# A change to a kernel

A Trainium2 kernel in raw Bass. Each change is traced through the code before it is run; then its result is given, and at the end why.

## The inputs

The reference program's inputs, by name, type and shape:

~~~text
L0_attn_x: float32 [8, 512, 128]
L0_attn_Wq: float32 [128, 128]
L0_attn_bq: float32 [128]
L0_attn_Wk: float32 [128, 128]
L0_attn_bk: float32 [128]
L0_attn_Wv: float32 [128, 128]
L0_attn_bv: float32 [128]
L0_attn_Wo: float32 [128, 128]
L0_attn_bo: float32 [128]
L0_ffn_W1: float32 [512, 128]
L0_ffn_b1: float32 [512]
L0_ffn_W2: float32 [128, 512]
L0_ffn_b2: float32 [128]
~~~

## The kernel

This version passes the check below. Parts that the changes do not touch are left out, as marked.

~~~python
import itertools
from contextlib import ExitStack
import numpy as np
import concourse.bass as bass
from concourse import mybir
ALU = mybir.AluOpType
ACT = mybir.ActivationFunctionType
AX_X = mybir.AxisListType.X
F32 = mybir.dt.float32
F32R = mybir.dt.float32r
F16 = mybir.dt.float16
BF16 = mybir.dt.bfloat16
P = 128
B, S, D = 8, 512, 128
H = 16
DH = D // H
F = 512
T = S // P
FT = F // P
QUAD = 4
NQ = H // QUAD
NPAIR = H // 2
PARTS = 2
PROD = PARTS * PARTS * DH
TILE_ROWS = 64
ROWS_EXP = TILE_ROWS
ROWS_MAX = ROWS_EXP - PARTS
STEPS = NPAIR * T
# ... lines 29 to 35 stand in the diff
ODD = 16
LN_EPS = 1e-5
Q_EPS = 1e-5
SCALE = float(DH) ** -0.5
STACK_LANDED = 16 * 4
ROWS_FILLED = 16 * 2
ROPE_STEPS = 5
SPLIT_STEPS = 2
FIRST_CONST_DMAS = 4
# ... lines 45 to 56 stand in the diff
    "e m out_T", "e m ffn1_stats@5 ffn1_up1", "e m", "e ffn1_up2 pv m", "e m ffn1_up3 pv max_T2", "e m", "e out m",
    "e m ffn1_down0", "e m ffn1_down1 attn_stats ffn2_stats", "e m", "e ffn1_down2 ffn1_down3 pv m", "e pv m",
    "e m max_T3 pv heads_copy0 ffn2_T", "e pv heads_T0 m", "e m ffn2_up0 pv ffn2_up1", "e m", "e v m", "e pv ffn2_up2 m",
# ... lines 60 to 70 left out
def work(b, n):
    found = []
    for word in PLANS[b][n].split():
        name, _, ahead = word.partition("@")
        name, part = (name[:-1], int(name[-1])) if name[-1].isdigit() else (name, 0)
        j = b + (int(ahead) if ahead else AHEAD.get(name.split("_")[0], 0))
# ... lines 77 to 83 stand in the diff
def first_ffn(part, j, banks):
    count = {"T": 1, "up": FT, "down": T}[part]
# ... lines 86 to 105 stand in the diff
END_FILL_SPLIT = 8
END_FILL_HIDDEN = 6
# ... lines 108 to 111 left out
        for use in work(*divmod(n, STEPS)):
# ... lines 113 to 118 left out
PLACE = {what: place for place, what in enumerate(SCORE_ORDER)}
def wait(engine, semaphore, value):
    if value > 0:
        engine.wait_ge(semaphore, value)
def macaron_layer(nc, x, w_qk, b_qk, wv, bv, wo, bo, w1, b1, w2, b2, ident, rope_cos, rope_sin, out):
    with ExitStack() as ctx:
        def sb(name, shape, dt=F32):
            return ctx.enter_context(nc.sbuf_tensor(name, shape, dt))
        def psum(name, shape, dt=F32):
            return ctx.enter_context(nc.psum_tensor(name, shape, dt))
        def sem(name):
            return ctx.enter_context(nc.semaphore(name))
        resid = sb("resid", [P, B * T, D])
        probs = sb("probs", [P, RING, QUAD, S])
        q_stack = sb("q_stack", [P, 2, NPAIR, S], F32R)
        k_stack = sb("k_stack", [P, 2, NPAIR, S], F32R)
# ... lines 135 to 140 left out
        w_proj = sb("w_proj", [P, 6, D])
        b1_col = sb("b1_col", [P, FT])
        bqk_col = sb("bqk_col", [P, 4])
# ... lines 144 to 146 left out
        ident_f = sb("ident_f", [P, P])
        ones_f = sb("ones_f", [P, P])
        cos_t = sb("cos_t", [P, S])
        sin_t = sb("sin_t", [P, S])
# ... lines 151 to 153 left out
        normed = {n: sb(f"normed_{n}", [P, T, D]) for n in ("ffn1", "attn", "ffn2")}
        stats = {n: sb(f"stats_{n}", [P, T, 6]) for n in normed}
        mean_var = {n: sb(f"mean_var_{n}", [P, T, 2]) for n in normed}
        var_eps = {n: sb(f"var_eps_{n}", [P, T]) for n in normed}
        rstd = {n: sb(f"rstd_{n}", [P, T]) for n in normed}
        xb = {n: sb(f"xb_{n}", [P, T, D]) for n in ("ffn1", "out", "ffn2")}
# ... lines 160 to 162 left out
        x_T = sb("x_T", [P, S])
        qk = {n: sb(f"{n}_32", [P, S]) for n in "qk"}
        qk_swap = {n: sb(f"{n}_swap", [P, S]) for n in "qk"}
        qk_parts = {n: sb(f"{n}_parts", [P, PARTS, S], F32R) for n in "qk"}
        rope_a = {n: sb(f"rope_a_{n}", [P, S]) for n in "qk"}
        rope_b = {n: sb(f"rope_b_{n}", [P, S]) for n in "qk"}
# ... lines 169 to 176 stand in the diff
        attn_out = sb("attn_out", [P, T, 2, NPAIR * DH])
        attn_T = sb("attn_T", [P, S])
        unit = psum("unit", [P, UNITS, 2, S])
        heads_acc = psum("heads_acc", [P, S])
        side = psum("side", [P, S])
        scratch = {n: nc.dram_tensor(f"{n}_scratch", [2, PARTS, PARTS, P, S], F32, kind="Internal").ap() for n in "qk"}
        s_x = [sem(f"x_landed_{j}") for j in range(B)]
        s_ident = sem("ident_landed")
# ... lines 185 to 187 left out
        s_const = sem("q_k_rope_consts_landed")
        s_late = sem("v_out_consts_landed")
# ... lines 190 to 192 left out
        s_rows_fill = [sem(f"stack_rows_filled_{k}") for k in ("even", "odd")]
        s_zeros = {n: sem(f"{n}_stack_slots_set_to_zero") for n in "qk"}
        s_v_fill = sem("v_heads_filled_with_constants")
# ... lines 196 to 202 left out
        s_stats = {n: sem(f"stats_done_{n}") for n in normed}
        s_var = {n: sem(f"var_ready_{n}") for n in normed}
        s_vareps = {n: sem(f"var_eps_ready_{n}") for n in normed}
        s_rstd = {n: sem(f"rstd_ready_{n}") for n in normed}
        s_normed = {n: sem(f"normed_{n}_ready") for n in normed}
        s_xb = {n: sem(f"xb_{n}_ready") for n in xb}
        s_T = {n: sem(f"normed_T_{n}_in_psum") for n in normed}
        s_hi = {n: sem(f"x_hi_{n}_ready") for n in ("ffn1", "ffn2")}
        s_lo = {n: sem(f"x_lo_{n}_ready") for n in ("ffn1", "ffn2")}
        s_up = {n: sem(f"up_{n}_in_psum") for n in ("ffn1", "ffn2")}
        s_hid = {n: sem(f"hidden_{n}_ready") for n in ("ffn1", "ffn2")}
        s_down = {n: sem(f"down_{n}_in_psum") for n in ("ffn1", "ffn2")}
        s_x1 = sem("x1_ready")
# ... lines 216 to 218 left out
        s_qk_psum = {n: sem(f"{n}_in_psum") for n in "qk"}
        s_qk = {n: sem(f"{n}_32_ready") for n in "qk"}
        s_swap = {n: sem(f"{n}_swap_landed") for n in "qk"}
        s_rope = {n: sem(f"{n}_rope_steps") for n in "qk"}
        s_first_psum = sem("first_q_k_projections_in_psum")
        s_first_rope = {n: sem(f"{n}_first_rope_steps") for n in "qk"}
        s_first_hi = {n: sem(f"{n}_first_hi_ready") for n in "qk"}
        s_first_lo = {n: sem(f"{n}_first_lo_ready") for n in "qk"}
        s_scratch = {n: sem(f"{n}_scratch_landed") for n in "qk"}
        s_stack_first = [sem(f"first_quads_landed_{k}") for k in ("even", "odd")]
        s_stack = [sem(f"stack_landed_{k}") for k in ("even", "odd")]
        s_v_psum = sem("v_in_psum")
        s_v = sem("v_heads_filled")
# ... lines 232 to 241 stand in the diff
        s_scoresT = sem("scores_T_in_psum")
        s_exp = sem("probs_ready")
# ... lines 244 to 273 left out
        def bank_of(b):
            if b == HEADS_BANK:
                return heads_acc[:]
            return side[:] if b == 0 else unit[:, UNITS - 1 - (b - 1) // 2, (b - 1) % 2, :]
        def tokens_of(b):
            return bank_of(b).rearrange("p (t d) -> p t d", t=T)
        def unit_of(use):
            return unit[:, use % UNITS, :, :]
        def unit_free(use):
            if use < UNITS:
                return None
            what, n = SCORE_ORDER[use - UNITS]
            return (s_max if what == "max" else s_exp), n + 1
# ... lines 287 to 294 stand in the diff
                return s_qk[name], index
            if name in ("q_first", "k_first"):
                return s_first_rope[name[0]], arg + 1
            if name in ("ffn1_up", "ffn2_up"):
                return s_hid[name[:4]], index * FT + (arg + 1)
            if name in ("ffn1_T", "ffn2_T"):
                return s_lo[name[:4]], index + 1
# ... lines 302 to 308 stand in the diff
        def end_up_bank(h, f):
            return bank_of(1 + 2 * h + f // 2)[:, f % 2 * (S // 2):(f % 2 + 1) * (S // 2)]
# ... lines 311 to 313 left out
        def ln_apply(engine, n, j):
            engine.wait_ge(s_rstd[n], j + 1)
            wait(engine, s_T[n], j)
            for t in range(T):
                engine.tensor_scalar(normed[n][:, t, :], resid[:, j * T + t, :], mean_var[n][:, t, 0:1],
                                     rstd[n][:, t:t + 1], ALU.subtract, ALU.mult).then_inc(s_normed[n], 1)
        def rotate_begin(engine, n, j):
# ... lines 321 to 327 stand in the diff
            done = (j - 1) * ROPE_STEPS
            engine.wait_ge(s_swap[n], j * 32)
            engine.tensor_tensor(rope_b[n][:], qk_swap[n][:], sin_t[:], ALU.mult).then_inc(s_rope[n], 1)
            engine.wait_ge(s_rope[n], done + 2)
            engine.tensor_tensor(rope_a[n][:], rope_a[n][:], rope_b[n][:], ALU.add).then_inc(s_rope[n], 1)
        def rope_parts(engine, n, j):
# ... lines 334 to 339 stand in the diff
                                 ALU.subtract).then_inc(s_rope[n], 1)
        def part_to_scratch(engine, n, j, c):
            to = scratch[n][j % 2, c, :, :, :] if n == "q" else scratch[n][j % 2, :, c, :, :]
            part = qk_parts[n][:, c, :].bitcast(F32).unsqueeze(1).to_broadcast([P, PARTS, S])
            engine.dma_start(to.rearrange("c p t -> p c t"), part).then_inc(s_scratch[n], 16)
        def rows_to_stack(engine, n, j, e, hs, landed):
            tile = q_stack if n == "q" else k_stack
            products = scratch[n][j % 2].rearrange("q k (d e h) t -> (q k d) e (h t)", d=DH, e=2)
            engine.dma_start(tile[64 * e:64 * e + PROD, j % 2, hs, :].bitcast(F32).rearrange("p h t -> p (h t)"),
                             products[:, e, hs.start * S:hs.stop * S]).then_inc(landed, 16)
        @block.sync
        def _(sp):
# ... lines 352 to 364 left out
            for n, w in enumerate((wv, wo)):
                sp.dma_start(w_proj[:, 4 + n, :], w).then_inc(s_late, 16)
            load_x(2)
            for j in range(3, B):
# ... lines 369 to 386 stand in the diff
                    part_to_scratch(sp, n, j, c)
            def stack(j, hs, landed):
                for n in "qk":
                    sp.wait_ge(s_scratch[n], (j + 1) * 16 * PARTS)
                if j == 1:
                    sp.wait_ge(s_zeros["q"], 2)
                wait(sp, s_scoresT, (j - 1) * STEPS)
                for e in range(2):
                    for n in "kq":
                        rows_to_stack(sp, n, j, e, hs, landed)
            def max_row(quad):
                g = quad % NQ
                sp.wait_ge(s_maxT, quad)
# ... lines 400 to 420 stand in the diff
                    max_row(1)
                    swap("q", 1)
                if on("values", b):
                    to_scratch("k", b + 1)
                if 0 < b < B:
                    max_row(b * NQ + 1)
# ... lines 427 to 451 left out
        def _(pe):
            def scores_of(k):
                if k >= ALL_STEPS:
                    return
# ... lines 456 to 465 stand in the diff
                for e in range(2):
                    part = slice(64 * e, 64 * e + ROWS_MAX)
                    mm = pe.matmul(to[:, e, :], q_stack[part, quad // NQ % 2, pair, t * P:(t + 1) * P],
                                   k_stack[part, quad // NQ % 2, pair, :],
                                   start=True, stop=True)
                mm.then_inc(s_scores, 1)
            def scores_T_of(n):
                quad, r = divmod(n, QSTEPS)
                pair = (quad % NQ) * 2 + r % 2
                kt = r // 2
# ... lines 476 to 482 stand in the diff
                to = unit_of(PLACE["exp", n])
                for e in range(2):
                    part = slice(64 * e, 64 * e + ROWS_EXP)
# ... lines 486 to 489 left out
            def values(burst):
                quad, kt = divmod(burst, T)
                b, g = divmod(quad, NQ)
# ... lines 493 to 499 stand in the diff
                for j in range(QUAD):
                    at = (kt * 2 + half) * QUAD + j
# ... lines 502 to 505 left out
            def side_work(use):
# ... lines 507 to 511 left out
                if held[b] is not None and not (name.endswith("_down") and arg):
                    pe.wait_ge(*bank_taken(*held[b]))
# ... lines 514 to 524 stand in the diff
                elif name == "heads_T":
                    pe.wait_ge(s_heads, index * 2 + arg + 1)
# ... lines 527 to 529 left out
                elif name == "out_T":
                    pe.wait_ge(s_attn, (index + 1) * 2)
                    for t in range(T):
# ... lines 533 to 548 stand in the diff
                    for t in range(T):
                        mm = pe.matmul(to[:, t * P:(t + 1) * P], lhs[:, t * P:(t + 1) * P], w_proj[:, w, :],
# ... lines 551 to 557 left out
                elif name.endswith("_down"):
                    if arg == 0:
                        pe.wait_ge(s_hid[which], (index + 1) * FT)
                    for n in range(FT):
                        mm = pe.matmul(to[:, arg * P:(arg + 1) * P], hidden[:, n, arg * P:(arg + 1) * P],
# ... lines 563 to 568 stand in the diff
                    pe.matmul(heads_acc[:, 0:2 * P], some[:, 0:P], some, start=True, stop=True)
            pe.wait_ge(s_ones, 1)
# ... lines 571 to 575 left out
            for use in PROLOGUE:
                if use[:3] == ("ffn1_up", 0, 0):
                    pe.wait_ge(s_wq, 1)
                if use[:3] == ("ffn1_down", 0, 0):
# ... lines 580 to 606 stand in the diff
                for use in work(*divmod(n, STEPS)):
                    if use[0] == "e":
                        scores_T_of(n)
                    elif use[0] == "m":
                        scores_of(next(maxima))
# ... lines 612 to 620 stand in the diff
                values(last_burst)
            pe.wait_ge(*bank_taken(*held[0]))
# ... lines 623 to 665 left out
        def _(act):
            def side_part(use):
                if use is None:
                    return
# ... lines 670 to 679 stand in the diff
                elif name == "attn_T":
                    act.wait_ge(s_T["attn"], index + 1)
                    act.activation(x_T[:], of, ACT.Copy).then_inc(s_xT, 1)
                elif name in ("ffn1_T", "ffn2_T"):
                    act.wait_ge(s_T[which], index + 1)
                    act.activation(x_hi[:], of, ACT.Copy).then_inc(s_hi[which], 1)
                elif name in ("q", "k"):
                    act.wait_ge(s_qk_psum[name], index)
                    wait(act, s_rope[name], (index - 1) * ROPE_STEPS)
                    n = "qk".index(name)
                    act.activation(qk[name][:], of, ACT.Identity, bias=bqk_col[:, n:n + 1]).then_inc(s_qk[name], 1)
                elif name.endswith("_up"):
                    act.wait_ge(s_up[which], index * FT + (arg + 1))
                    act.activation(hidden[:, arg, :], of, ACT.Relu, bias=b1_col[:, arg:arg + 1]).then_inc(s_hid[which], 1)
                elif name == "out_T":
                    act.wait_ge(s_outT_psum, index + 1)
                    act.activation(attn_T[:], of, ACT.Copy).then_inc(s_outT, 1)
            def exps(n):
# ... lines 698 to 701 left out
                act.activation(probs[:, burst % RING, 2 * pp:2 * pp + 2, :], unit_of(PLACE["exp", n]), ACT.Exp,
                               scale=SCALE).then_inc(s_exp, 1)
            def take_heads(half):
# ... lines 705 to 714 stand in the diff
            act.activation(hidden[:, 0, :], w1_raw[:], ACT.Abs, accum_out=abs_sum[:, 0:1]).then_inc(s_abs, 1)
            act.wait_ge(s_w2, 16)
            act.activation(hidden[:, 1, :], w2_raw[:].rearrange("p n d -> p (n d)"), ACT.Abs,
# ... lines 718 to 756 stand in the diff
            act.wait_ge(s_headsT, B * 2 - 1)
            for h, cols in enumerate(end_columns):
                act.activation(heads[:, cols], heads_acc[:, cols], ACT.Copy).then_inc(s_end_heads, 1)
# ... lines 760 to 774 left out
        def _(dve):
            def ln_stats(n, j):
                if n == "ffn1":
                    dve.wait_ge(s_x[j], 16)
                else:
                    dve.wait_ge(s_x1 if n == "attn" else s_x2, j + 1)
                for t in range(T):
                    dve.bn_stats(stats[n][:, t, :], resid[:, j * T + t, :]).then_inc(s_stats[n], 1)
                dve.wait_ge(s_stats[n], (j + 1) * T)
                wait(dve, s_normed[n], j * T)
                for t in range(T):
                    dve.bn_aggr(mean_var[n][:, t, :], stats[n][:, t, :]).then_inc(s_var[n], 1)
# ... lines 787 to 796 stand in the diff
                whole = maxima[:, quad % 2, :, :]
                dve.tensor_scalar(max_parts[:, :, 0, :], whole, 1.0, 0.0, ALU.mult, ALU.add).then_inc(s_split, 1)
# ... lines 799 to 815 left out
            def side_part(use):
# ... lines 817 to 841 left out
                elif name.endswith("_down") and arg == T - 1:
                    dve.wait_ge(s_down[which], index + 1)
                    dve.wait_ge(s_xb[which], index + 1)
                    dve.tensor_tensor(batch_rows(index), tokens_of(b), xb[which][:], ALU.add)\
                       .then_inc(s_x1 if which == "ffn1" else s_y, 1)
# ... lines 847 to 852 stand in the diff
            dve.tensor_scalar(thr[:, 0, :], side[:, 0:2], 1.0 / (F * D), Q_EPS, ALU.mult, ALU.add).then_inc(s_thr, 1)
# ... lines 854 to 870 left out
            dve.tensor_scalar(b2_half[:], rows[:, 2:3, :], 0.5, None, ALU.mult).then_inc(s_b2h, 1)
            ln_apply(dve, "ffn1", 1)
# ... lines 873 to 914 stand in the diff
                    else:
                        side_part(use)
# ... lines 917 to 959 left out
        def _(pool):
# ... lines 961 to 977 left out
            pool.wait_ge(s_v_fill, 1)
            pool.memset(v_heads[:].rearrange("p b h w -> p (b h) w")[:, :, DH:WIN:2 * ODD], 1.0).then_inc(s_v_fill, 1)
# ... lines 980 to 990 stand in the diff
            ln_rstd("ffn1", 3)
            ln_apply(pool, "ffn1", 3)
# ... lines 993 to 1069 left out
~~~

## The check

Each version is built for the chip and then run in the instruction-level simulator with its race detector on. The run must end, and the outputs must be finite and agree with the reference within bounds. A version can fail by a data race, a semaphore race, a deadlock, NaN or inf, wrong values, a read of memory that it has not written, or a refusal by the build. The simulator fills memory that was never written with NaN and refuses most reads of bytes that still belong to an earlier tile.

## Change 1, to the kernel above

~~~diff
--- before.py
+++ after.py
@@ -29,7 +29,7 @@
 QSTEPS = 2 * T
 ALL_STEPS = B * STEPS
 ALL_QUADS = B * NQ
-OPEN_MAX = 8
+OPEN_MAX = 6
 RING = 4
 UNITS = 3
 WIN = 48
@@ -45,12 +45,13 @@
 LATE_CONST_DMAS = 4
 AHEAD = {"ffn1": 4, "attn": 2, "k": 2, "q": 2, "v": 1, "out": -1, "ffn2": -1}
 FIRST = [
-    "e m fill1", "e m first_max_T1", "e m m fill2 attn_T@1", "e m m fill2 k@1", "e m m q@1", "e m m ffn1_T@3",
-    "e m pv m max_T1", "e m pv m ffn1_up0@3", "e m pv ffn1_up1@3", "e m pv ffn1_up2@3", "e m ffn1_up3@3",
-    "e m pv max_T2 ffn1_stats", "e m ffn1_down0@3 ffn1_down1@3", "e pv m ffn1_down2@3 ffn1_down3@3 ", "e m", "e pv m v",
-    "e m attn_stats ffn1_T", "e m pv", "e m heads_copy0 ffn1_up0", "e m max_T3 ffn1_stats@5", "e pv m ffn1_up1",
-    "e m heads_T0 pv", "e m ffn1_up2 ffn1_up3", "e m pv ffn1_down0", "e m ffn1_down1 ffn1_down2 ffn1_down3", "e m pv",
-    "e m max_T4", "e pv m attn_T", "e m k", "e pv m", "e m q", "e m pv",
+    "e m ffn1_T@2", "e m", "e m ffn1_up0@2 attn_stats@1", "e m ffn1_up1@2 first_rows1", "e m m ffn1_up2@2",
+    "e m m ffn1_up3@2 ffn1_stats@3", "e m pv m ffn1_down0@2 ffn1_down1@2", "e m pv m ffn1_down2@2 ffn1_down3@2 attn_T@1",
+    "e m pv m max_T1 k@1", "e m pv ffn1_T@3 m", "e m q@1 m", "e m pv m ffn1_up0@3", "e m max_T2 ffn1_stats ffn1_up1@3",
+    "e pv m ffn1_up2@3", "e m ffn1_up3@3", "e pv m v", "e m attn_stats ffn1_down0@3 ffn1_down1@3", "e m pv",
+    "e m heads_copy0 ffn1_down2@3 ffn1_down3@3 ", "e m max_T3 ffn1_stats@5 ffn1_T", "e pv m ffn1_up0",
+    "e m heads_T0 pv ffn1_up1", "e m ffn1_up2 ffn1_up3", "e m pv ffn1_down0", "e m ffn1_down1 ffn1_down2 ffn1_down3",
+    "e m pv", "e m max_T4", "e pv m attn_T", "e m k", "e pv m", "e m q", "e m pv",
 ]
 STEADY = [
     "e m ffn1_T", "e m", "e pv m heads_copy1@-1 ffn1_up0", "e m pv max_T1", "e m", "e heads_T1@-1 pv m", "e m pv",
@@ -77,7 +78,7 @@
         if name == "max_T":
             part, j = 0, b * NQ + part
         if 0 <= j < (ALL_QUADS if name == "max_T" else B):
-            found.append((name, part, j, HEADS_BANK if name == "first_max_T" else 0))
+            found.append((name, part, j, 0))
     return found
 def on(kind, b):
     return {"ffn1": b + 4 < B, "proj": b + 2 < B, "values": b + 1 < B, "post": b > 0}[kind]
@@ -86,20 +87,24 @@
     return [(f"ffn1_{part}", t, j, banks[t % len(banks)]) for t in range(count)]
 PROLOGUE = (first_ffn("T", 0, [0]) + first_ffn("up", 0, [1, 2, 3, 4]) + first_ffn("down", 0, [5])
             + first_ffn("T", 1, [0]) + first_ffn("up", 1, [1, 2, 3, 4])
-            + [("attn_T", 0, 0, 0), ("k_first", 0, 0, 5), ("k_first", 1, 0, 6), ("q_first", 0, 0, 1), ("q_first", 1, 0, 2),
-               ("v", 0, 0, 3)]
-            + first_ffn("down", 1, [4]) + first_ffn("T", 2, [0]) + first_ffn("up", 2, [1, 2, 3, 0]))
+            + [("attn_T", 0, 0, 0), ("k_first", 0, 0, 5), ("k_first", 1, 0, 6)])
+HALF = S // 2
+Q_HALVES = [(part, half, 1 + part) for half in range(2) for part in range(2)]
 SIDE_BANKS = 7
 HEADS_BANK = SIDE_BANKS
-BESIDE_MAX = dict(zip((0, 1, 2, 3), first_ffn("down", 2, [0])))
-BESIDE_MAX_TAKEN = 7
-FIRST_MAX_T = {6: 0}
+WHOLE, FIRST_HALF, SECOND_HALF = slice(0, S), slice(0, HALF), slice(HALF, S)
+SPREAD = [("k", 0, WHOLE, 3), ("q", 0, FIRST_HALF, HEADS_BANK), ("k", 1, WHOLE, 4), ("q", 0, SECOND_HALF, 0),
+          ("q", 1, WHOLE, HEADS_BANK)]
+SPREAD_SET = 2 * 2 * PARTS + 1
+SPREAD_OF_HEADS, SPREAD_OF_SIDE = 2, 4
+MAX_NEEDS = [2, 3, 4, 4, 5, 5, 5, 5]
+OPENING_DOWN = ("ffn1_down", 0, 1, 0)
+OPENING = [("v", 0, 0, 0), ("fill", 4), ("spread", 0), ("spread", 1), ("spread", 2), ("max", 0), ("spread", 3), ("max", 1),
+           ("spread", 4), ("max", 2), ("ffn1_down", 0, 1, 0), ("max", 3), ("ffn1_down", 1, 1, 0), ("max", 4),
+           ("rows_spread", 0), ("max", 5), ("ffn1_down", 2, 1, 0), ("rows_max", 0), ("ffn1_down", 3, 1, 0)]
+BESIDE_MAX_TAKEN = 5
 FILL = {("ffn1_up", 0, 0): 8, ("k_first", 0, 0): 6}
 FILL_FIRST = 20
-FILL_BEFORE_MAX = 10
-FILL_BETWEEN_MAX = 4
-FILL_BEFORE_EXP = 14
-FILL_BESIDE_EXP = 4
 END_FILL_HEADS = 4
 END_FILL_OUT = 4
 END_FILL_NORM = 24
@@ -169,8 +174,11 @@
         minus_rows = sb("minus_rows", [PARTS, S])
         maxima = sb("maxima", [P, 2, 2, QSTEPS])
         max_parts = sb("max_parts", [P, 2, PARTS, QSTEPS], F32R)
-        first_parts = sb("first_parts", [P, 2, 2, PARTS, T], F32R)
-        first_max_T = [sb(f"first_max_T_{p}", [2 * PARTS * T, P]) for p in range(2)]
+        spread = sb("spread", [P, 2, 2, PARTS, P], F32R)
+        ident_r = sb("ident_r", [P, P], F32R)
+        minus_col = sb("minus_col", [P, 1])
+        minus_parts = sb("minus_parts", [P, 2, PARTS])
+        max_cols = sb("max_cols", [P, T, P], F32R)
         max_T = sb("max_T", [2 * PARTS * QSTEPS, P])
         heads = sb("heads", [P, S])
         sums_inv = sb("sums_inv", [P, T, NPAIR])
@@ -232,10 +240,16 @@
         s_scores = sem("scores_in_psum")
         s_max = sem("maxima_done")
         s_split = sem("max_split_steps")
+        s_blank = sem("spread_and_max_cols_set_to_zero")
+        s_spread = sem("spread_patterns_set")
+        s_minus = sem("minus_col_steps")
+        s_spread_psum = sem("first_operands_spread_in_psum")
+        s_first_stack = sem("first_operands_in_stack")
         s_first_split = sem("first_max_split_steps")
-        s_first_maxT_psum = sem("first_max_T_in_psum")
-        s_first_maxT = sem("first_max_T_ready")
-        s_first_maxrow = [sem(f"first_max_rows_landed_{p}") for p in range(2)]
+        s_first_rows_psum = sem("first_max_rows_in_psum")
+        s_first_rows = sem("first_max_rows_in_stack")
+        s_first_down = sem("first_down_halves_in_psum")
+        s_first_x1 = sem("first_x1_half_ready")
         s_maxT_psum = sem("max_T_in_psum")
         s_maxT = sem("max_T_ready")
         s_maxrow = sem("max_rows_landed")
@@ -287,8 +301,6 @@
         def bank_taken(name, arg, index, _):
             if name == "max_T":
                 return s_maxT, index
-            if name == "first_max_T":
-                return s_first_maxT, arg + 1
             if name == "heads_T":
                 return s_attn, index * 2 + arg + 1
             if name in ("q", "k"):
@@ -302,7 +314,9 @@
             return {"attn_T": s_xT, "v": s_v, "out_T": s_outT, "out": s_x2,
                     "ffn1_down": s_x1, "ffn2_down": s_y}[name], index + 1
         def stacked(j, g):
-            return (s_stack_first if g == 0 else s_stack)[j % 2], (j // 2 + 1) * STACK_LANDED
+            return (s_stack_first if g == (1 if j == 0 else 0) else s_stack)[j % 2], (j // 2 + 1) * STACK_LANDED
+        def spread_to(n, pair, cols):
+            return (q_stack if n == "q" else k_stack)[:, 0, pair, cols]
         last = B - 1
         ends = [slice(h * T // 2, (h + 1) * T // 2) for h in range(2)]
         end_columns = [slice(h * S // 2, (h + 1) * S // 2) for h in range(2)]
@@ -321,7 +335,7 @@
             done = (j - 1) * ROPE_STEPS
             engine.wait_ge(s_qk[n], j)
             if j == 1:
-                engine.wait_ge(s_first_lo[n], 1)
+                engine.wait_ge(s_first_lo[n], 2 if n == "q" else 1)
             wait(engine, s_rope[n], done)
             engine.tensor_tensor(rope_a[n][:], qk[n][:], cos_t[:], ALU.mult).then_inc(s_rope[n], 1)
         def rotate_end(engine, n, j):
@@ -334,6 +348,8 @@
             done = (j - 1) * ROPE_STEPS
             engine.wait_ge(s_rope[n], done + 3)
             wait(engine, s_scratch[n], j * 16 * PARTS)
+            if j == 1:
+                engine.wait_ge(s_first_rows_psum, 2)
             engine.tensor_scalar(qk_parts[n][:, 0, :], rope_a[n][:], 1.0, 0.0, ALU.mult, ALU.add).then_inc(s_rope[n], 1)
             engine.wait_ge(s_rope[n], done + 4)
             engine.tensor_tensor(qk_parts[n][:, 1, :], rope_a[n][:], qk_parts[n][:, 0, :].bitcast(F32),
@@ -369,18 +385,21 @@
                 load_x(j)
             def minus_between(slot):
                 sp.wait_ge(s_zeros["k"], slot + 1)
+                pairs = slice(2 if slot == 0 else 0, NPAIR)
                 for e in range(2):
-                    to = k_stack[TILE_ROWS * e + ROWS_MAX:TILE_ROWS * (e + 1), slot, :, :].bitcast(F32)
-                    sp.dma_start(to, minus_rows[:].unsqueeze(1).to_broadcast([PARTS, NPAIR, S])).then_inc(s_rows_fill[slot], 16)
+                    to = k_stack[TILE_ROWS * e + ROWS_MAX:TILE_ROWS * (e + 1), slot, pairs, :].bitcast(F32)
+                    sp.dma_start(to, minus_rows[:].unsqueeze(1).to_broadcast([PARTS, pairs.stop - pairs.start, S]))\
+                      .then_inc(s_rows_fill[slot], 16)
             sp.wait_ge(s_row_values, 1)
             minus_between(0)
+            minus_between(1)
             def swap(n, j):
                 sp.wait_ge(s_qk[n], j)
                 sp.dma_start(qk_swap[n][0:P // 2, :], qk[n][P // 2:P, :]).then_inc(s_swap[n], 16)
                 sp.dma_start(qk_swap[n][P // 2:P, :], qk[n][0:P // 2, :]).then_inc(s_swap[n], 16)
             def to_scratch(n, j):
                 if j > 1:
-                    sp.wait_ge(*stacked(j - 2, 0))
+                    sp.wait_ge(*stacked(j - 2, 1 if j == 2 else 0))
                     sp.wait_ge(*stacked(j - 2, NQ - 1))
                 for c in range(PARTS):
                     sp.wait_ge(s_rope[n], (j - 1) * ROPE_STEPS + ROPE_STEPS - PARTS + c + 1)
@@ -400,21 +419,14 @@
                 for e in range(2):
                     sp.dma_start(q_stack[64 * e + ROWS_MAX:64 * e + ROWS_EXP, quad // NQ % 2, g * 2:(g + 1) * 2, :].bitcast(F32),
                                  max_T[e * PARTS * QSTEPS:(e + 1) * PARTS * QSTEPS, :]).then_inc(s_maxrow, 16)
-            for c, ready in enumerate((s_first_hi["k"], s_first_lo["k"])):
-                sp.wait_ge(ready, 1)
-                part_to_scratch(sp, "k", 0, c)
-            sp.wait_ge(s_scratch["k"], 16 * PARTS)
-            for e in range(2):
-                rows_to_stack(sp, "k", 0, e, slice(0, 2), s_stack_first[0])
-            sp.wait_ge(*stacked(0, 0))
+            for n, parts in (("k", 1), ("q", 2)):
+                for c, ready in enumerate((s_first_hi[n], s_first_lo[n])):
+                    sp.wait_ge(ready, parts)
+                    part_to_scratch(sp, n, 0, c)
+            sp.wait_ge(s_zeros["k"], 1)
             sp.wait_ge(s_zeros["q"], 1)
-            stack(0, slice(2, NPAIR), s_stack[0])
-            minus_between(1)
-            for p in range(2):
-                sp.wait_ge(s_first_maxT, p + 1)
-                for e in range(2):
-                    sp.dma_start(q_stack[64 * e + ROWS_MAX:64 * e + ROWS_EXP, 0, p, :].bitcast(F32),
-                                 first_max_T[p][e * PARTS * T:(e + 1) * PARTS * T, :]).then_inc(s_first_maxrow[p], 16)
+            stack(0, slice(2, 4), s_stack_first[0])
+            stack(0, slice(4, NPAIR), s_stack[0])
             for b in range(B + 1):
                 if b == 0:
                     swap("k", 1)
@@ -456,10 +468,12 @@
                 quad, r = divmod(k, QSTEPS)
                 pair = (quad % NQ) * 2 + r // T
                 t = r % T
-                if r == 0:
+                if quad == 0:
+                    pe.wait_ge(s_first_stack, MAX_NEEDS[r])
+                elif r == 0:
                     pe.wait_ge(*stacked(*divmod(quad, NQ)))
-                    if quad == NQ:
-                        pe.wait_ge(s_rows_fill[1], ROWS_FILLED)
+                    if quad in (1, NQ):
+                        pe.wait_ge(s_rows_fill[quad // NQ], ROWS_FILLED)
                 if (free := unit_free(PLACE["max", k])) is not None:
                     pe.wait_ge(*free)
                 to = unit_of(PLACE["max", k])
@@ -476,7 +490,7 @@
                 if quad == 0:
                     pair, kt = divmod(r, T)
                     if kt == 0:
-                        pe.wait_ge(s_first_maxrow[pair], 32)
+                        pe.wait_ge(s_first_rows, pair + 1)
                 elif r == 0:
                     pe.wait_ge(s_maxrow, quad * 32)
                 pe.wait_ge(*unit_free(PLACE["exp", n]))
@@ -493,7 +507,7 @@
                 half, odd = divmod(g, 2)
                 pe.wait_ge(s_exp, T + burst + 1 if quad == 0 else 2 * (burst + 1))
                 if burst == 0:
-                    pe.wait_ge(s_first_maxT, 2)
+                    pe.wait_ge(s_first_rows, 2)
                 if kt == 0 and not odd:
                     pe.wait_ge(s_v, b + 1)
                     wait(pe, s_heads, quad // 2)
@@ -514,11 +528,7 @@
                 held[b] = use
                 to = bank_of(b)
                 which = name.split("_")[0]
-                if name == "first_max_T":
-                    pe.wait_ge(s_first_split, (arg + 1) * SPLIT_STEPS)
-                    pe.transpose(to[0:2 * PARTS * T, 0:P], first_parts[:, arg, :, :, :].bitcast(F32).rearrange("p e c t -> p (e c t)"),
-                                 ident_f[:]).then_inc(s_first_maxT_psum, 1)
-                elif name == "max_T":
+                if name == "max_T":
                     pe.wait_ge(s_split, index * SPLIT_STEPS)
                     pe.transpose(to[0:2 * PARTS * QSTEPS, 0:P], max_parts[:].bitcast(F32).rearrange("p e c n -> p (e c n)"),
                                  ident_f[:]).then_inc(s_maxT_psum, 1)
@@ -533,16 +543,19 @@
                         mm = pe.transpose(to[:, t * P:(t + 1) * P], attn_out[:, t, :, :].rearrange("p g d -> p (g d)"), ident_f[:])
                     mm.then_inc(s_outT_psum, 1)
                 elif name in ("ffn1_T", "attn_T", "ffn2_T"):
-                    pe.wait_ge(s_normed[which], (index + 1) * T)
+                    if index > 0:
+                        pe.wait_ge(s_normed[which], (index + 1) * T)
                     for t in range(T):
+                        if index == 0:
+                            pe.wait_ge(s_normed[which], t + 1)
                         mm = pe.transpose(to[:, t * P:(t + 1) * P], normed[which][:, t, :], ident_f[:])
                     mm.then_inc(s_T[which], 1)
                 elif name in ("q", "k"):
                     pe.wait_ge(s_xT, index + 1)
                     pe.matmul(to, w_proj[:, "qk".index(name), :], x_T[:], start=True, stop=True).then_inc(s_qk_psum[name], 1)
-                elif name in ("q_first", "k_first"):
+                elif name == "k_first":
                     pe.wait_ge(s_xT, 1)
-                    pe.matmul(to, w_proj[:, 2 * arg + "qk".index(name[0]), :], x_T[:], start=True, stop=True).then_inc(s_first_psum, 1)
+                    pe.matmul(to, w_proj[:, 2 * arg + 1, :], x_T[:], start=True, stop=True).then_inc(s_first_psum, 1)
                 elif name in ("v", "out"):
                     lhs, w = (x_T, 4) if name == "v" else (attn_T, 5)
                     pe.wait_ge(s_xT if name == "v" else s_outT, index + 1)
@@ -563,6 +576,8 @@
                                        w2_q[:, n, :], start=(n == 0), stop=(n == FT - 1))
                     if arg == T - 1:
                         mm.then_inc(s_down[which], 1)
+                    elif which == "ffn1" and index == 0 and arg == T // 2 - 1:
+                        mm.then_inc(s_first_down, 1)
             def fill(count):
                 some = ones_f[:].bitcast(BF16)
                 for _ in range(count):
@@ -580,27 +595,60 @@
                     pe.wait_ge(s_wq, 2)
                 if use[:3] == ("k_first", 0, 0):
                     pe.wait_ge(s_const, 16 * FIRST_CONST_DMAS)
-                if use[0] == "v":
-                    pe.wait_ge(s_late, 16 * LATE_CONST_DMAS)
                 fill(FILL.get(use[:3], 0))
                 side_work(use)
-            fill(FILL_BEFORE_MAX)
-            pe.wait_ge(s_rows_fill[0], ROWS_FILLED)
-            for k in range(OPEN_MAX):
-                if k in FIRST_MAX_T:
-                    side_work(("first_max_T", FIRST_MAX_T[k], 0, HEADS_BANK))
-                if k < UNITS:
-                    for b in (SIDE_BANKS - 2 - 2 * k, SIDE_BANKS - 1 - 2 * k):
+            for part, half, b in Q_HALVES:
+                if half == 0:
+                    pe.wait_ge(*bank_taken(*held[b]))
+                cols = slice(half * HALF, (half + 1) * HALF)
+                pe.matmul(bank_of(b)[:, cols], w_proj[:, 2 * part, :], x_T[:, cols], start=True, stop=True).then_inc(s_first_psum, 1)
+            def spread_over(n, pair, cols, to, last):
+                for c in range(PARTS):
+                    mm = pe.matmul(to, spread[:, pair, "qk".index(n), c, :], qk_parts[n][:, c, cols], start=(c == 0),
+                                   stop=(last and c == PARTS - 1))
+                return mm
+            def rows_spread(pair):
+                if pair == 0:
+                    pe.wait_ge(s_first_stack, len(SPREAD))
+                else:
+                    pe.wait_ge(s_first_rows, pair)
+                spread_over("q", pair, WHOLE, heads_acc[:], False)
+            def rows_max(pair):
+                pe.wait_ge(s_first_split, (pair + 1) * SPLIT_STEPS)
+                for t in range(T):
+                    mm = pe.matmul(heads_acc[:, t * P:(t + 1) * P], max_cols[:, t, :], ident_r[:], start=False, stop=(t == T - 1))
+                mm.then_inc(s_first_rows_psum, 1)
+            pe.wait_ge(s_late, 16 * LATE_CONST_DMAS)
+            pe.wait_ge(s_spread, SPREAD_SET)
+            for use in OPENING:
+                if use[0] == "fill":
+                    fill(use[1])
+                elif use[0] == "spread":
+                    n, pair, cols, b = SPREAD[use[1]]
+                    pe.wait_ge(s_first_lo[n], 2 if n == "q" and cols.stop == S else 1)
+                    if b == 0:
+                        pe.wait_ge(*bank_taken(*held[0]))
+                        held[0] = None
+                    elif b != HEADS_BANK:
                         pe.wait_ge(*bank_taken(*held[b]))
-                scores_of(k)
-                if k in BESIDE_MAX:
-                    side_work(BESIDE_MAX[k])
-                elif k < min(FIRST_MAX_T):
-                    fill(FILL_BETWEEN_MAX)
+                    elif use[1] == len(SPREAD) - 1:
+                        pe.wait_ge(s_first_stack, SPREAD_OF_HEADS)
+                    spread_over(n, pair, cols, bank_of(b)[:, cols], True).then_inc(s_spread_psum, 1)
+                elif use[0] == "max":
+                    if use[1] == 0:
+                        pe.wait_ge(s_first_rope["k"], 2)
+                    if use[1] == 2:
+                        pe.wait_ge(s_first_rope["q"], 5)
+                    scores_of(use[1])
+                elif use[0] == "rows_spread":
+                    rows_spread(use[1])
+                elif use[0] == "rows_max":
+                    rows_max(use[1])
+                else:
+                    if use == OPENING_DOWN:
+                        pe.wait_ge(s_first_stack, SPREAD_OF_SIDE)
+                    side_work(use)
             held[1:SIDE_BANKS] = [None] * (SIDE_BANKS - 1)
-            pe.wait_ge(s_first_maxT, 1)
-            fill(FILL_BEFORE_EXP)
-            pe.wait_ge(s_v_fill, 2)
             burst = 0
             maxima = itertools.count(OPEN_MAX)
             for n in range(ALL_STEPS):
@@ -612,9 +660,9 @@
                     elif use[0] == "pv":
                         values(burst)
                         burst += 1
-                    elif use[0] == "fill":
-                        pe.wait_ge(s_first_maxT, use[1])
-                        fill(FILL_BESIDE_EXP)
+                    elif use[0] == "first_rows":
+                        rows_spread(use[1])
+                        rows_max(use[1])
                     else:
                         side_work(use)
             for last_burst in range(burst, ALL_STEPS // 2):
@@ -670,10 +718,7 @@
                 name, arg, index, b = use
                 of = bank_of(b)
                 which = name.split("_")[0]
-                if name == "first_max_T":
-                    act.wait_ge(s_first_maxT_psum, arg + 1)
-                    act.activation(first_max_T[arg][:], of[0:2 * PARTS * T, 0:P], ACT.Copy).then_inc(s_first_maxT, 1)
-                elif name == "max_T":
+                if name == "max_T":
                     act.wait_ge(s_maxT_psum, index)
                     wait(act, s_maxrow, (index - 1) * 32)
                     act.activation(max_T[:], of[0:2 * PARTS * QSTEPS, 0:P], ACT.Copy).then_inc(s_maxT, 1)
@@ -705,10 +750,25 @@
                 act.wait_ge(s_pv, (half + 1) * 2 * T)
                 wait(act, s_headsT, half)
                 act.activation(heads[:], heads_acc[:], ACT.Copy).then_inc(s_heads, 1)
-            def zeros(n, slot):
+            def zeros(n, slot, pairs, done):
                 tile = q_stack if n == "q" else k_stack
-                act.activation(tile[:, slot, :, :].rearrange("p h t -> p (h t)"), ones_f[:, 0:1].to_broadcast([P, NPAIR * S]),
-                               ACT.Copy, scale=0.0).then_inc(s_zeros[n], 1)
+                cols = (pairs.stop - pairs.start) * S
+                fill = act.activation(tile[:, slot, pairs, :].rearrange("p h t -> p (h t)"), ones_f[:, 0:1].to_broadcast([P, cols]),
+                                      ACT.Copy, scale=0.0)
+                if done:
+                    fill.then_inc(s_zeros[n], 1)
+            def first_hi(n, cols):
+                act.activation(qk_parts[n][:, 0, cols], rope_a[n][:, cols], ACT.Copy).then_inc(s_first_hi[n], 1)
+            def take_spread(place):
+                n, pair, cols, b = SPREAD[place]
+                act.wait_ge(s_spread_psum, place + 1)
+                if n == "k":
+                    act.activation(spread_to(n, pair, cols), bank_of(b)[:, cols], ACT.Identity, bias=minus_col[:]).then_inc(s_first_stack, 1)
+                else:
+                    act.activation(spread_to(n, pair, cols), bank_of(b)[:, cols], ACT.Copy).then_inc(s_first_stack, 1)
+            def take_rows(pair):
+                act.wait_ge(s_first_rows_psum, pair + 1)
+                act.activation(spread_to("q", pair, WHOLE), heads_acc[:], ACT.Copy).then_inc(s_first_rows, 1)
             act.dma_start(w1_raw[:], w1).then_inc(s_w1, 16)
             act.dma_start(w2_raw[:], w2.rearrange("(n p) d -> p n d", p=P)).then_inc(s_w2, 16)
             act.wait_ge(s_w1, 16)
@@ -718,39 +778,38 @@
                            accum_out=abs_sum[:, 1:2]).then_inc(s_abs, 1)
             act.wait_ge(s_b1, 16)
             act.wait_ge(s_ones, 1)
-            zeros("k", 0)
+            zeros("k", 0, slice(2, NPAIR), True)
             for use in PROLOGUE:
-                name, part, j, _ = use
                 if use[:3] == ("ffn1_T", 0, 1):
-                    zeros("q", 0)
-                if name in ("q_first", "k_first"):
-                    if part == 1:
-                        act.wait_ge(s_first_rope[name[0]], 3)
-                        act.activation(qk_parts[name[0]][:, 0, :], rope_a[name[0]][:], ACT.Copy).then_inc(s_first_hi[name[0]], 1)
-                elif name == "v":
-                    for c, ready in enumerate((s_first_hi["q"], s_first_lo["q"])):
-                        act.wait_ge(ready, 1)
-                        part_to_scratch(act, "q", 0, c)
-                elif name == "ffn1_T" and j == 2:
+                    zeros("q", 0, slice(2, NPAIR), True)
+                    zeros("k", 1, slice(0, 4), False)
+                if use[:3] == ("ffn1_up", 0, 1):
+                    zeros("k", 1, slice(4, NPAIR), True)
+                if use[0] != "k_first":
                     side_part(use)
-                    act.wait_ge(s_scratch["q"], 16 * PARTS)
-                    act.wait_ge(s_zeros["q"], 1)
-                    for e in range(2):
-                        rows_to_stack(act, "q", 0, e, slice(0, 2), s_stack_first[0])
-                else:
-                    side_part(use)
-            act.wait_ge(s_const, 16 * FIRST_CONST_DMAS)
-            zeros("k", 1)
-            zeros("q", 1)
-            side_part(("first_max_T", 0, 0, HEADS_BANK))
+            zeros("q", 1, slice(0, 4), False)
+            act.wait_ge(s_first_rope["k"], 3)
+            first_hi("k", WHOLE)
+            act.wait_ge(s_first_rope["q"], 3)
+            first_hi("q", FIRST_HALF)
+            act.wait_ge(s_minus, 3)
+            take_spread(0)
+            take_spread(1)
+            act.wait_ge(s_first_rope["q"], 6)
+            first_hi("q", SECOND_HALF)
+            take_spread(2)
+            take_spread(3)
+            take_spread(4)
+            zeros("q", 1, slice(4, NPAIR), True)
+            take_rows(0)
             for n in range(ALL_STEPS):
                 for use in work(*divmod(n, STEPS)):
                     if use[0] == "e":
                         exps(n)
                     elif use[0] == "heads_copy":
                         take_heads(use[2] * 2 + use[1])
-                    elif use[0] == "fill":
-                        continue
+                    elif use[0] == "first_rows":
+                        take_rows(use[1])
                     else:
                         side_part(use)
             act.wait_ge(s_pv, B * NQ * T)
@@ -787,10 +846,11 @@
             def split_first_max(p):
                 dve.wait_ge(s_max, (p + 1) * T)
                 whole = maxima[:, 0, :, p * T:(p + 1) * T]
-                dve.tensor_scalar(first_parts[:, p, :, 0, :], whole, 1.0, 0.0, ALU.mult, ALU.add).then_inc(s_first_split, 1)
+                hi, lo = (max_cols[:].rearrange("p t (e r) -> p e t r", e=2)[:, :, :, ROWS_MAX + c] for c in range(PARTS))
+                wait(dve, s_first_rows_psum, p)
+                dve.tensor_scalar(hi, whole, 1.0, 0.0, ALU.mult, ALU.add).then_inc(s_first_split, 1)
                 dve.wait_ge(s_first_split, p * SPLIT_STEPS + 1)
-                dve.tensor_tensor(first_parts[:, p, :, 1, :], whole, first_parts[:, p, :, 0, :].bitcast(F32),
-                                  ALU.subtract).then_inc(s_first_split, 1)
+                dve.tensor_tensor(lo, whole, hi.bitcast(F32), ALU.subtract).then_inc(s_first_split, 1)
             def split_max(quad):
                 dve.wait_ge(s_max, (quad + 1) * QSTEPS)
                 wait(dve, s_maxT_psum, quad - 1)
@@ -847,6 +907,8 @@
             dve.memset(ones_f[:], 1.0).then_inc(s_ones, 1)
             dve.memset(minus_rows[:], -1.0).then_inc(s_row_values, 1)
             dve.memset(minus_half[:], -0.5).then_inc(s_minus_half, 1)
+            dve.memset(spread[:], 0.0).then_inc(s_blank, 1)
+            dve.memset(max_cols[:], 0.0).then_inc(s_blank, 1)
             ln_stats("ffn1", 0)
             ln_apply(dve, "ffn1", 0)
             dve.wait_ge(s_gamma, 1)
@@ -873,42 +935,65 @@
             ln_stats("ffn1", 2)
             dve.wait_ge(s_late, 16 * LATE_CONST_DMAS)
             dve.tensor_copy(bv_rows[:], rows[:, 0:1, :].to_broadcast([P, T, D])).then_inc(s_bv, 1)
-            side_part(("ffn1_down", T - 1, 0, 5))
-            ln_stats("attn", 0)
+            dve.wait_ge(s_ident, 16)
+            dve.tensor_scalar(minus_parts[:], ident_f[:].rearrange("p (e r) -> p e r", e=2)[:, :, ROWS_MAX:], -1.0, None,
+                              ALU.mult).then_inc(s_minus, 1)
+            dve.wait_ge(s_minus, 1)
+            dve.tensor_tensor(minus_parts[:, 0, :], minus_parts[:, 0, :], minus_parts[:, 1, :], ALU.add).then_inc(s_minus, 1)
+            dve.wait_ge(s_minus, 2)
+            dve.tensor_tensor(minus_col[:], minus_parts[:, 0, 0:1], minus_parts[:, 0, 1:2], ALU.add).then_inc(s_minus, 1)
+            for h, ts in enumerate(ends):
+                dve.wait_ge(*((s_first_down, 1) if h == 0 else (s_down["ffn1"], 1)))
+                dve.wait_ge(s_xb["ffn1"], 1)
+                ready = s_first_x1 if h == 0 else s_x1
+                dve.tensor_tensor(resid[:, ts, :], tokens_of(5)[:, ts, :], xb["ffn1"][:, ts, :], ALU.add).then_inc(ready, 1)
+                dve.wait_ge(ready, 1)
+                for t in range(ts.start, ts.stop):
+                    dve.bn_stats(stats["attn"][:, t, :], resid[:, t, :]).then_inc(s_stats["attn"], 1)
+            dve.wait_ge(s_stats["attn"], T)
+            for t in range(T):
+                dve.bn_aggr(mean_var["attn"][:, t, :], stats["attn"][:, t, :]).then_inc(s_var["attn"], 1)
             side_part(("ffn1_T", 0, 1, 0))
             ln_apply(dve, "attn", 0)
+            def first_rope(n, part, cols, b, use):
+                c = 2 * part + "qk".index(n)
+                dve.wait_ge(s_first_psum, use)
+                dve.scalar_tensor_tensor(out=(rope_a, rope_b)[part][n][:, cols], in0=bank_of(b)[:, cols], scalar=bqk_col[:, c:c + 1],
+                                         in1=(cos_t, sin_t)[part][:, cols], op0=ALU.add, op1=ALU.mult).then_inc(s_first_rope[n], 1)
+            def first_sum(n, cols, done):
+                dve.wait_ge(s_first_rope[n], done)
+                dve.tensor_tensor(rope_a[n][:, cols], rope_a[n][:, cols], rope_b[n][:, cols], ALU.add).then_inc(s_first_rope[n], 1)
+            def first_lo(n, cols, parts):
+                dve.wait_ge(s_first_hi[n], parts)
+                dve.tensor_tensor(qk_parts[n][:, 1, cols], rope_a[n][:, cols], qk_parts[n][:, 0, cols].bitcast(F32), ALU.subtract)\
+                   .then_inc(s_first_lo[n], 1)
             dve.wait_ge(s_const, 16 * FIRST_CONST_DMAS)
-            first_banks = {(name[0], part): bank_of(b) for name, part, _, b in PROLOGUE if name.endswith("_first")}
-            for use, n in enumerate("kq"):
-                for part, (to, by) in enumerate(((rope_a, cos_t), (rope_b, sin_t))):
-                    c = 2 * part + "qk".index(n)
-                    dve.wait_ge(s_first_psum, 2 * use + part + 1)
-                    dve.scalar_tensor_tensor(out=to[n][:], in0=first_banks[n, part], scalar=bqk_col[:, c:c + 1], in1=by[:],
-                                             op0=ALU.add, op1=ALU.mult).then_inc(s_first_rope[n], 1)
-                dve.wait_ge(s_first_rope[n], 2)
-                dve.tensor_tensor(rope_a[n][:], rope_a[n][:], rope_b[n][:], ALU.add).then_inc(s_first_rope[n], 1)
-            for n in "kq":
-                dve.wait_ge(s_first_hi[n], 1)
-                dve.tensor_tensor(qk_parts[n][:, 1, :], rope_a[n][:], qk_parts[n][:, 0, :].bitcast(F32), ALU.subtract)\
-                   .then_inc(s_first_lo[n], 1)
+            first_rope("k", 0, WHOLE, 5, 1)
+            first_rope("k", 1, WHOLE, 6, 2)
+            first_sum("k", WHOLE, 2)
+            first_rope("q", 0, FIRST_HALF, 1, 3)
+            first_rope("q", 1, FIRST_HALF, 2, 4)
+            first_sum("q", FIRST_HALF, 2)
+            first_lo("k", WHOLE, 1)
+            first_rope("q", 0, SECOND_HALF, 1, 5)
+            first_lo("q", FIRST_HALF, 1)
+            first_rope("q", 1, SECOND_HALF, 2, 6)
+            first_sum("q", SECOND_HALF, 5)
             dve.wait_ge(s_v_fill, 2)
             dve.wait_ge(s_bv, 1)
-            side_part(("v", 0, 0, 3))
-            ln_apply(dve, "ffn1", 2)
-            side_part(("ffn1_down", T - 1, 1, 4))
-            side_part(("ffn1_T", 0, 2, 0))
-            ln_stats("attn", 1)
-            ln_stats("ffn1", 3)
+            side_part(("v", 0, 0, 0))
+            first_lo("q", SECOND_HALF, 2)
+            dve.wait_ge(s_blank, 2)
             for k in range(OPEN_MAX):
                 max_of(k)
                 if k == BESIDE_MAX_TAKEN:
-                    side_part(BESIDE_MAX[max(BESIDE_MAX)])
+                    side_part(OPENING[-1])
             further = itertools.count(OPEN_MAX)
             for n in range(ALL_STEPS):
                 for use in work(*divmod(n, STEPS)):
                     if use[0] == "m":
                         max_of(next(further))
-                    elif use[0] == "fill":
+                    elif use[0] == "first_rows":
                         continue
                     elif use[0].endswith("_stats"):
                         ln_stats(use[0].split("_")[0], use[2])
@@ -980,11 +1065,24 @@
             pool.wait_ge(s_minus_half, 1)
             ln_rstd("ffn1", 0)
             ln_rstd("ffn1", 1)
+            pool.wait_ge(s_ident, 16)
+            pool.wait_ge(s_blank, 1)
+            channels = ident_f[:].rearrange("p (d e h) -> p e d h", d=DH, e=2)
+            for pair in range(2):
+                for n in "kq":
+                    for c in range(PARTS):
+                        pattern = spread[:, pair, "qk".index(n), c, :].rearrange("p (e r) -> p e r", e=2)[:, :, 0:PROD]
+                        pattern = pattern.rearrange("p e (q k d) -> p e q k d", q=PARTS, k=PARTS)
+                        to = pattern[:, :, c, :, :] if n == "q" else pattern[:, :, :, c, :]
+                        pool.tensor_scalar(to, channels[:, :, :, pair].unsqueeze(2).to_broadcast([P, 2, PARTS, DH]), 1.0, 0.0,
+                                           ALU.mult, ALU.add).then_inc(s_spread, 1)
+            pool.tensor_scalar(ident_r[:], ident_f[:], 1.0, 0.0, ALU.mult, ALU.add).then_inc(s_spread, 1)
             pool.wait_ge(s_b2h, 1)
             add_bias("ffn1", 0)
             ln_rstd("ffn1", 2)
             ln_rstd("attn", 0)
             add_bias("ffn1", 1)
+            ln_apply(pool, "ffn1", 2)
             ln_rstd("attn", 1)
             ln_apply(pool, "attn", 1)
             add_bias("ffn1", 2)
~~~

### Trace

1. Hunks in order.
- `OPEN_MAX` 8→6.
- `FIRST` is rewritten: no `fill` or `first_max_T`; adds `first_rows1`, `ffn1_*@2`, `attn_stats@1`.
- `PROLOGUE` is shortened; `Q_HALVES`, `SPREAD`, `MAX_NEEDS`, `OPENING` are new (banks 0–6 and `HEADS_BANK`).
- New SBUF tiles `spread`, `ident_r`, `minus_col`, `minus_parts`, `max_cols`; new semaphores from `s_blank` to `s_first_x1`.
- `stacked` names another semaphore for j = 0, `rotate_begin` waits for a higher value for q, and `rope_parts` gets a new wait.
- SP: `minus_between` covers fewer pairs in slot 0, both parts go to scratch from SP, `stack(0, ...)` covers pairs 2–7.
- PE: waits in `scores_of`, `scores_T_of`, `values`; the spread and rows matmuls; the opening loop.
- ACT: split zero fills, `take_spread`, `take_rows`.
- DVE: `max_cols` split, x1 in halves, rope in halves. Pool: patterns, `ln_apply(pool, "ffn1", 2)`.

2. Do the score counts still match? The lines of `FIRST` hold 5, 3, 5, 5, 3, 4 and 7 entries, total 32 = `STEPS` (8·4). Eight entries hold two `m` (indices 4 to 11), so 40 maxima plus 6 open gives 46. Before it was 38 + 8 = 46. The `pv` count is 15 in both. The counts agree.

3. Are the spread patterns right? `channels` reads column `(d e h)`, the order of `rows_to_stack`. For q, `pattern[:, :, c, :, :]` fixes q and repeats over k; for k the other way. PROD = 2·2·8 = 32 columns per half of 64. Output rows 32–63 are zero from the memset, and Pool waits `s_blank` 1, whose first increment follows `spread`. Eight patterns plus `ident_r` give `SPREAD_SET` = 9. `minus_parts` takes columns 62, 63, 126, 127 of the identity negated, and two sums leave -1 exactly in those rows. The k bias therefore replaces the omitted DMA rows of pairs 0 and 1.

4. Opening operands. `SPREAD` places 0–4 give k0, q0 first half, k1, q0 second half, q1. Max 0 and 1 (t = 0, 1) need the first two operands; `MAX_NEEDS` 2 and 3. Max 2 needs q0 second half, place 3: value 4. Max 4 needs q1, place 4: value 5. Max 0 uses unit 0 (banks 5, 6), freed by `s_first_rope["k"]` 2. Max 1 uses banks 3, 4, freed by takes 0 and 2, value 3. Max 2 uses banks 1, 2; the q increments are two multiplies, a sum, two multiplies, so 5 means both second halves are read. These uses are ordered.

5. Rows into q. `rows_spread(0)` waits five takes, then `rows_max(0)` waits `s_first_split` 2, which needs `s_max` 4. `take_rows(0)` rewrites pair 0 only after that, so the four maxima reads are over. `rows_spread(1)` waits `s_first_rows` 1; `max_cols` is rewritten only after `s_first_rows_psum` 1. With `max_cols[:, t, :]` stationary and `ident_r` moving, rows 62, 63, 126, 127 receive the transposed maxima. `rope_parts` at j = 1 waits `s_first_rows_psum` 2, which closes reuse of `qk_parts`.

6. Can two engines meet in one bank? PE increments `s_first_down` after arg 1, then writes args 2 and 3 into bank 5 with no wait on DVE. DVE, past `(s_first_down, 1)`, reads `tokens_of(5)[:, 0:2, :]` in that bank. The bytes differ, but the bank and quadrants are the same. `Q_HALVES` does likewise in banks 1 and 2: DVE may read the first half after `s_first_psum` 3 while PE writes the second. The Trainium skill's PSUM page says such accesses raise a collision even at disjoint columns. Whether they overlap depends on timing, and whether the detector counts disjoint bytes is not settled by the printed lines. It stays a possible B.

7. Scratch and stack. SP writes both parts of k and q, 32 each; `stack(0, slice(2, 4), s_stack_first[0])` issues four DMAs, 64 = `STACK_LANDED`. `stacked(0, 1)` now names that semaphore, and at j = 2 the first-quad target is 128. Quad 1 also waits `s_rows_fill[0]` 32, from two DMAs. `to_scratch` for j = 2 uses `stacked(0, 1)`. All agree.

8. Layer norms and down. DVE does x1 of batch 1 after max 5 through `OPENING[-1]` = `("ffn1_down", 3, 1, 0)`. PE's `ffn1_T@2` at n = 0 waits `s_x1` 2, met before max 6. Pool's `ln_apply` for j = 2 waits `s_T` 2, so its increments of `s_normed` come after PE's wait for 8. `attn_stats@1` at n = 2 feeds Pool's `ln_rstd("attn", 1)`. No cycle here.

9. First trips of the PE loop. At n = 0, `scores_T_of(0)` waits `s_first_rows` 1, met by the opening. At n = 3, `first_rows1` runs; it needs max 7, which was issued at n = 1. At n = 4, pair 1 starts and waits `s_first_rows` 2, met by `take_rows(1)` at n = 3.

10. When does quad 1 begin? `divmod(8, QSTEPS)` with `QSTEPS` = 8 gives quad 1, r = 0, so `scores_T_of(8)` executes `pe.wait_ge(s_maxrow, quad * 32)`, value 32. Who raises it? SP's `max_row(1)`, two DMAs of 16, after `sp.wait_ge(s_maxT, quad)` with value 1. ACT raises `s_maxT` in `side_part` for `max_T`, after `act.wait_ge(s_maxT_psum, index)`. PE raises `s_maxT_psum` at the word `max_T1`.

11. Where is `max_T1` in the new plan? Indices: 0 `ffn1_T@2`, 1 `e m`, 2 `ffn1_up0@2`, 3 `first_rows1`, 4 `ffn1_up2@2`, 5 `ffn1_up3@2`, 6 `down0@2 down1@2`, 7 `down2@2 down3@2 attn_T@1`, 8 `"e m pv m max_T1 k@1"`. The total of 32 in step 2 supports this count. Formerly it stood in the seventh entry, n = 6, two entries before quad 1.

12. Does anything run it before the wait at n = 8? `work` appends words in order, and the PE loop runs `scores_T_of(n)` for `e`, the first word. The `max_T1` transpose is the fifth word of the same entry, on the same queue. `part, j = 0, b * NQ + part` gives index 1, the needed quad. The removed `s_first_maxrow` was a separate semaphore, and the new rows path never increments `s_maxrow`. PE thus waits for 32 while the transpose that leads to it sits behind the wait. `max_T2` (n = 12, needed at 16) and `max_T3` (n = 19, needed at 24) are early enough; only quad 1 is late.

13. Weighing. The cycle PE → ACT → SP → PE at n = 8 is certain on every schedule. The same-bank accesses of step 6 come earlier in time but are only possible, and depend on the detector treating disjoint columns as a conflict. The forecast is a run that never ends, with PE stuck on `s_maxrow` at the first transposed scores of quad 1.

Verdict before the run: it deadlocks (chance of passing: 3 in 100).

### Result

The version was refused by the build.

~~~text
AssertionError: memset: ap has dtype dt.float32r, which MEMSET cannot write (the compiler back end fails NEFF generation with NCC_IXCG864, an ISA check); memset a float32 bitcast of the access pattern instead, ap.bitcast(dt.float32), which fills it with the constant's float32 bits (a float32r matmul truncates the low 12 mantissa bits of whatever the tile holds)
  line 1165, in kernel: macaron_layer(nc, *args, out)
  line 833, in macaron_layer: @block.vector
  line 910, in _: dve.memset(spread[:], 0.0).then_inc(s_blank, 1)
~~~

## Trying a fix

The message says `memset` cannot write `dt.float32r`; line 910 names `dve.memset(spread[:], 0.0)`. The change allocates `spread` with `F32R` and clears it directly. The next line does the same to `max_cols`, also `F32R`, so it would be refused next. Both need `bitcast(F32)`; zero has the same bits, and the matmuls keep their `F32R` operands.

The refusal hides steps 10 to 12: `scores_T_of(8)` waits `s_maxrow` 32 before `max_T1` in its own entry. Moving that word alone is insufficient: SP runs `swap("k", 1)` before `max_row(1)`, and `k@1` also stands behind that wait. With this order on SP kept, both words must precede n = 8. Entry 7 suits: six opening maxima plus four plus six reach 16 by n = 6, and `attn_T@1` there feeds `k@1`.

~~~diff
--- before.py
+++ after.py
@@ -47,6 +47,7 @@
 FIRST = [
     "e m ffn1_T@2", "e m", "e m ffn1_up0@2 attn_stats@1", "e m ffn1_up1@2 first_rows1", "e m m ffn1_up2@2",
-    "e m m ffn1_up3@2 ffn1_stats@3", "e m pv m ffn1_down0@2 ffn1_down1@2", "e m pv m ffn1_down2@2 ffn1_down3@2 attn_T@1",
-    "e m pv m max_T1 k@1", "e m pv ffn1_T@3 m", "e m q@1 m", "e m pv m ffn1_up0@3", "e m max_T2 ffn1_stats ffn1_up1@3",
+    "e m m ffn1_up3@2 ffn1_stats@3", "e m pv m ffn1_down0@2 ffn1_down1@2",
+    "e m pv m ffn1_down2@2 ffn1_down3@2 attn_T@1 k@1 max_T1",
+    "e m pv m", "e m pv ffn1_T@3 m", "e m q@1 m", "e m pv m ffn1_up0@3", "e m max_T2 ffn1_stats ffn1_up1@3",
     "e pv m ffn1_up2@3", "e m ffn1_up3@3", "e pv m v", "e m attn_stats ffn1_down0@3 ffn1_down1@3", "e m pv",
     "e m heads_copy0 ffn1_down2@3 ffn1_down3@3 ", "e m max_T3 ffn1_stats@5 ffn1_T", "e pv m ffn1_up0",
@@ -908,6 +909,6 @@
             dve.memset(minus_rows[:], -1.0).then_inc(s_row_values, 1)
             dve.memset(minus_half[:], -0.5).then_inc(s_minus_half, 1)
-            dve.memset(spread[:], 0.0).then_inc(s_blank, 1)
-            dve.memset(max_cols[:], 0.0).then_inc(s_blank, 1)
+            dve.memset(spread[:].bitcast(F32), 0.0).then_inc(s_blank, 1)
+            dve.memset(max_cols[:].bitcast(F32), 0.0).then_inc(s_blank, 1)
             ln_stats("ffn1", 0)
             ln_apply(dve, "ffn1", 0)
~~~

Both clears become float32 writes of zero, so the refusal should go. `k@1` and `max_T1` now precede the wait of quad 1, while the counts of `m`, `pv` and entries stay 40, 15 and 32. SP can pass `swap("k", 1)` and reach `max_row(1)`. Remaining risks are the same-bank accesses of step 6, a further build rule on the new operands, and left-out DVE or Pool lines whose order may not suit the moved words. A pass is somewhat likelier than not. Chance of passing: 57 in 100.

The patched version failed with a data race.

~~~text
PsumBankConflict: PSUM bank conflict (core 0): DVE READ(unit) and the earlier PE WRITE(unit) both use PSUM bank 0, partitions 0-31, and nothing orders them: the earlier instruction is PE instruction #57 and engine DVE is only synchronized with PE instructions through #49. Two engines may not access one 2048-byte PSUM bank within the same 32-partition quadrant at the same time, reads included and whether or not their bytes overlap (here partitions 0-127 on PE and 0-127 on DVE): the bank is one single-ported RAM per partition and the hardware does not arbitrate. On trn2 the NEFF runs to completion and NRT reports TRAINIUM_NC_ERROR_TYPE_PSUM_COLLISION (NRT_EXEC_COMPLETED_WITH_ERR, code 1004), a colliding read can return corrupted data and a colliding Activation or DVE write is mostly dropped; measured for every pairing of a PE write, an Activation read or write and a DVE read or write in one block, clean across quadrants and across banks. Order the two with a semaphore wait, or put them on different banks. (neuron-cc's scheduler fences such pairs, in a pass concourse does not run; Tile 
~~~

### A second try, on top of the first

The first try's faults no longer show: the build passes `memset`, and a PSUM conflict they hid now appears. PSUM bank 0 is likely `unit[:, 0, 0, :]`, bank 5 in `bank_of`. DVE waits `s_first_down` 1, raised after `arg` 1, and reads `tokens_of(5)`; PE goes on into that bank with two more args of `FT` = 4 matmuls. Eight instructions separate #49 from #57. Step 6 named this as possible. The change's halved x1 sets it off.

Putting args 2 and 3 in bank 6, unused until `k_first` 1, keeps the halves; `held[6]` then makes that use wait `s_x1`. `Q_HALVES` repeats the slip in banks 1 and 2: each second half must wait until DVE has read the first, `s_first_rope["q"]` 1 and 2.

~~~diff
--- before.py
+++ after.py
@@ -87,5 +87,5 @@
     count = {"T": 1, "up": FT, "down": T}[part]
     return [(f"ffn1_{part}", t, j, banks[t % len(banks)]) for t in range(count)]
-PROLOGUE = (first_ffn("T", 0, [0]) + first_ffn("up", 0, [1, 2, 3, 4]) + first_ffn("down", 0, [5])
+PROLOGUE = (first_ffn("T", 0, [0]) + first_ffn("up", 0, [1, 2, 3, 4]) + first_ffn("down", 0, [5, 5, 6, 6])
             + first_ffn("T", 1, [0]) + first_ffn("up", 1, [1, 2, 3, 4])
             + [("attn_T", 0, 0, 0), ("k_first", 0, 0, 5), ("k_first", 1, 0, 6)])
@@ -602,4 +602,6 @@
                 if half == 0:
                     pe.wait_ge(*bank_taken(*held[b]))
+                else:
+                    pe.wait_ge(s_first_rope["q"], part + 1)
                 cols = slice(half * HALF, (half + 1) * HALF)
                 pe.matmul(bank_of(b)[:, cols], w_proj[:, 2 * part, :], x_T[:, cols], start=True, stop=True).then_inc(s_first_psum, 1)
@@ -948,5 +950,5 @@
                 dve.wait_ge(s_xb["ffn1"], 1)
                 ready = s_first_x1 if h == 0 else s_x1
-                dve.tensor_tensor(resid[:, ts, :], tokens_of(5)[:, ts, :], xb["ffn1"][:, ts, :], ALU.add).then_inc(ready, 1)
+                dve.tensor_tensor(resid[:, ts, :], tokens_of(5 + h)[:, ts, :], xb["ffn1"][:, ts, :], ALU.add).then_inc(ready, 1)
                 dve.wait_ge(ready, 1)
                 for t in range(ts.start, ts.stop):
~~~

DVE now reads bank 5 while PE writes bank 6, and `s_down` orders the second read. The new PE waits close no cycle: DVE needs only `s_first_psum` 3 and 4 for its first-half reads, and both are raised before PE waits. A left-out line could assume that the first down projection lies wholly in bank 5. Another order or build fault later in the opening may still be hidden, so a pass is likely but not sure. Chance of passing: 66 in 100.

The patched version passed the check.

The run confirms the patch as a whole, though not on a chip. It cures the faults: both clears write float32, both words precede quad 1, and no bank is shared unordered. The hang and the `Q_HALVES` conflict were never run alone. Each second q half of PE now waits for DVE's read of the first half in the same bank. "each second half must wait" is too strong: separate banks would also do. The mapping of bank 0 was marked likely.

## Why change 1 failed

The rule that decides the case comes from the message: MEMSET has no float32r output, so the dtype of the access pattern, here the tile's declared `F32R`, settles it while the block is being built. In the printed lines the kernel before the change never memsets an `F32R` tile on DVE: its memsets there go to `ones_f`, `minus_rows` and `minus_half`, and ACT fills the stacks in `zeros`.

The second fault falls under the rule on the Trainium skill's PSUM page: two engines may not meet in one bank and quadrant, even at disjoint columns. Before the change DVE took the whole of the first down projection through `side_part(("ffn1_down", T - 1, 0, 5))`, and each first q projection was one whole matmul in its bank.

The hang, which no run showed, follows from queue order: PE cannot reach a word that stands behind its own wait.

On a chip. The build refuses this version, so no program exists and nothing reaches a chip.

The trace in hindsight. Step 3 went wrong. It took the blanking as settled, "Output rows 32–63 are zero from the memset", and looked only at the order of `s_blank`. Step 1 listed the new tiles without their dtypes. The printed code gave hints: `zeros` fills the `F32R` stacks by an ACT activation, and DMAs into them use `.bitcast(F32)`.

Step 6 found the second fault in both places but left it as "a possible B". The first try's run settled that the check counts disjoint bytes in one bank, and that it needs no actual overlap in time: a missing order is enough.

The cycle of steps 10 to 12 recounts correctly in the printed lines, but no run showed it, since the build refusal came first and the first try moved the words. Step 12 also stopped short: `swap("k", 1)` stands before `max_row(1)` on SP, so `k@1` was late as well. Step 13 forecast a hang where the build refused the version.

To carry over. When a change adds a memset, compare the dtype of the access pattern it is given with what the instruction may write before tracing any semaphores. To memset a float32r tile, pass a float32 bitcast of its access pattern. When a change halves a result to hand it over early, check that the producer's later writes into the same PSUM bank and quadrants are ordered after the read, or go to another bank.
